# A change to a kernel

A Trainium2 kernel in Tile. Each change is traced through the code before it is run; then its result is given, and at the end why.

## The inputs

The reference program's inputs, by name, type and shape:

~~~text
L0_attn_x: float32 [1, 2048, 128]
L0_attn_Wq: float32 [128, 128]
L0_attn_bq: float32 [128]
L0_attn_Wk: float32 [128, 128]
L0_attn_bk: float32 [128]
L0_attn_Wv: float32 [128, 128]
L0_attn_bv: float32 [128]
L0_attn_Wo: float32 [128, 128]
L0_attn_bo: float32 [128]
L0_ffn_router_w: float32 [16, 128]
L0_ffn_gate_up_proj: float32 [16, 128, 256]
L0_ffn_down_proj: float32 [16, 128, 128]
L0_ffn_shared_gate_w: float32 [512, 128]
L0_ffn_shared_up_w: float32 [512, 128]
L0_ffn_shared_down_w: float32 [128, 512]
L0_c: float32 [1, 128]
L0_wmod: float32 [128, 768]
L1_attn_Wk: float32 [128, 16]
L1_attn_Wv: float32 [128, 16]
L1_attn_Wq: float32 [8, 128, 16]
L1_attn_Wp: float32 [128, 128]
L1_attn_bp: float32 [128]
L1_ffn_W_r: float32 [128, 128]
L1_ffn_W_k: float32 [128, 128]
L1_ffn_W_v: float32 [128, 128]
L1_ffn_mu_r: float32 [128]
L1_ffn_mu_k: float32 [128]
L1_c: float32 [1, 128]
L1_wmod: float32 [128, 768]
~~~

## The kernel

This version passes the check below. Parts that the changes do not touch are left out, as marked.

~~~python
import math
from contextlib import ExitStack
import concourse.bass as bass
import concourse.tile as tile
from concourse import mybir
from concourse.ap import dram_disjoint_views
from concourse.masks import make_identity
from concourse._compat import with_exitstack
F32 = mybir.dt.float32
F32R = mybir.dt.float32r
I32 = mybir.dt.int32
U32 = mybir.dt.uint32
AF = mybir.ActivationFunctionType
ALU = mybir.AluOpType
AX = mybir.AxisListType
PSUM = bass.MemoryType.PSUM
P = 128
T = 2048
NT = T // P
QB = 512
NB = T // QB
TB = QB // P
H0, D0 = 16, 8
H1, D1 = 8, 16
NE = 16
NS = 4
SLOTS = NT + NE - 1
CLEAR = 4
LEAD = 8
W = 32
HG = P // W
RT = 64
VW = 9
MASKED = -2.0 ** 100
LOWEST = -3.0e38
V_BQ, V_BK, V_BO, V_C0, V_C1, V_BP, V_MUR, V_MUK, NV = 0, 1, 2, 3, 4, 5, 6, 7, 8
@with_exitstack
def two_layers(ctx: ExitStack, tc: tile.TileContext, a: dict, out: bass.AP):
    nc = tc.nc
    const = ctx.enter_context(tc.tile_pool(name="const", bufs=1))
    ident = const.tile([P, P], F32, name="ident")
    make_identity(nc, ident)
    eps = const.tile([P, 1], F32, name="eps")
    nc.gpsimd.memset(eps, 1e-5)
    def load(name, shape, eng, src=None):
        t = const.tile(shape, F32, name=name + "_sb", tag=name)
        eng.dma_start(out=t, in_=a[name] if src is None else src)
        return t
    x = const.tile([P, NT, P], F32, name="x")
    xv = a["x"].rearrange("(t p) c -> p t c", p=P)
    def load_x(b, eng):
        eng.dma_start(out=x[:, b * TB:(b + 1) * TB, :], in_=xv[:, b * TB:(b + 1) * TB, :])
    load_x(0, nc.sync)
    vec = load("vec", [P, NV], nc.scalar)
    load_x(1, nc.scalar)
    wmod = [load("wmod0", [P, 6 * P], nc.sync)]
    load_x(2, nc.sync)
# ... lines 58 to 63 stand in the diff
    wo0 = load("wo0", [P, P], nc.sync)
    wr0 = load("wr0", [P, NE], nc.sync)
    wsg = load("wsg", [P, NS * P], nc.sync)
    wsu = load("wsu", [P, NS * P], nc.sync)
    wsd = load("wsd", [P, NS, P], nc.sync)
    wk1 = load("wk1", [P, P], nc.sync)
    wv1 = load("wv1", [P, W], nc.sync)
    wq1 = load("wq1", [P, P], nc.sync)
    wq1s = load("wq1s", [P, 4, P], nc.sync)
    wo1 = load("wo1", [P, P], nc.sync)
    wfr = load("wfr", [P, P], nc.sync)
    wfk = load("wfk", [P, P], nc.sync)
    wfv = load("wfv", [P, P], nc.sync)
    def vcol(i, n=1):
        return vec[:, i:i + n]
    last_rows = const.tile([P, 1], F32, name="last_rows")
    nc.vector.tensor_reduce(last_rows, ident[:, 31::32], AX.X, ALU.add)
    mods = []
    sg = const.tile([P, 2], F32, name="sg")
    sc = const.tile([P, 2], F32, name="sc")
    def modulation(layer, ps):
        if layer == 0:
            nc.scalar.activation(sg, vcol(V_C0, 2), AF.Sigmoid)
            nc.vector.tensor_mul(sc, sg, vcol(V_C0, 2))
        for j in range(6):
            nc.tensor.matmul(ps[:, j:j + 1], wmod[layer][:, j * P:(j + 1) * P],
                             sc[:, layer:layer + 1], start=True, stop=True)
        m = const.tile([P, 6], F32, name=f"mod{layer}", tag=f"mod{layer}")
        nc.vector.tensor_copy(m, ps[:, :6])
        for j in (1, 4):
            nc.vector.tensor_scalar_add(m[:, j:j + 1], m[:, j:j + 1], 1.0)
        mods.append(m)
    def gates(layer):
        for j in (2, 5):
            g = mods[layer][:, j:j + 1]
            sign = const.tile([P, 1], F32, name=f"sign{layer}{j}", tag=f"sign{layer}{j}")
            nc.vector.tensor_scalar(sign, g, 0.0, 2.0, ALU.is_ge, ALU.mult)
            nc.vector.tensor_scalar_add(sign, sign, -1.0)
            mag = const.tile([P, 1], F32, name=f"mag{layer}{j}", tag=f"mag{layer}{j}")
            nc.vector.scalar_tensor_tensor(mag, g, -1.0, g, ALU.mult, ALU.max)
            nc.vector.tensor_scalar_max(mag, mag, 0.25)
            nc.vector.tensor_mul(g, sign, mag)
    later = const.tile([P, QB], F32, name="later")
    nc.gpsimd.memset(later, 0.0)
    nc.gpsimd.affine_select(out=later, in_=later, compare_op=ALU.is_ge, fill=MASKED,
                            base=QB - P, pattern=[[-1, QB]], channel_multiplier=1)
    low = const.tile([P, 2, 2], F32, name="low")
    for i, at in enumerate((ident.rearrange("p (r c) -> p r c", c=4)[:, :, 2:4],
# ... lines 112 to 117 stand in the diff
    nc.gpsimd.memset(blank, 0.0)
    iota = const.tile([P, 32], F32, name="iota")
    nc.gpsimd.iota(iota, pattern=[[P, 32]], base=0, channel_multiplier=0,
                   allow_small_or_imprecise_dtypes=True)
    at = [const.tile([P, NE], F32, name=f"at{b}") for b in range(NB + 1)]
    nc.gpsimd.iota(at[0], pattern=[[T, NE]], base=0, channel_multiplier=0,
                   allow_small_or_imprecise_dtypes=True)
    earlier = const.tile([P, NE, NE], F32, name="earlier")
    nc.gpsimd.memset(earlier, float(P))
    nc.gpsimd.affine_select(out=earlier, in_=earlier, compare_op=ALU.is_gt, fill=0.0,
                            base=0, pattern=[[1, NE], [-1, NE]], channel_multiplier=0)
    ones_f = const.tile([P, P], F32, name="ones_f")
    nc.gpsimd.memset(ones_f, 1.0)
    ones_r = const.tile([P, P], F32R, name="ones_r")
    nc.scalar.copy(ones_r, ones_f)
    nc.gpsimd.affine_select(out=ones_f, in_=ones_f, compare_op=ALU.is_gt, fill=0.0,
                            base=0, pattern=[[1, P]], channel_multiplier=-1)
    before_r = const.tile([P, P], F32R, name="before_r")
    nc.scalar.copy(before_r, ones_f)
    rank = const.tile([P, NE], F32, name="rank")
    for e in range(NE):
        nc.gpsimd.memset(rank[:, e:e + 1], float(NE - e))
    def layernorm_T(hT, off, scale, shift, tagp):
        with tc.tile_pool(name=tagp + "_s", bufs=1) as one, \
                tc.tile_pool(name=tagp + "_w", bufs=4) as wp, \
                tc.tile_pool(name=tagp + "_p", bufs=4, space=PSUM) as pp:
# ... lines 144 to 151 left out
            for b in range(NB):
                ps = pp.tile([P, QB], F32, name=f"{tagp}ps{b}", tag="ps")
                for i in range(TB):
                    t = b * TB + i
                    xn = wp.tile([P, P], F32, name=f"{tagp}xn{t}", tag="xn")
                    nc.vector.tensor_scalar(xn, x[:, t, :], mv[:, t, 0:1], rstd[:, t:t + 1],
                                            ALU.subtract, ALU.mult)
                    nc.tensor.transpose(ps[:, i * P:(i + 1) * P], xn, ident)
                nc.scalar.activation(hT[:, off + b * QB:off + (b + 1) * QB], ps, AF.Identity,
                                     bias=shift, scale=scale)
    lnp = ctx.enter_context(tc.tile_pool(name="lnp", bufs=2))
# ... lines 163 to 182 left out
    def normal(b, name, mv, rstd):
        xn = lnp.tile([P, TB, P], F32, name=name + "xn", tag="xn")
# ... lines 185 to 188 left out
    def turn_normal(ps, xn, dst, scale, shift):
        for i in range(TB):
            nc.tensor.transpose(ps[:, i * P:(i + 1) * P], xn[:, i, :], ident)
        nc.scalar.activation(dst, ps, AF.Identity, bias=shift, scale=scale)
    def add_to_x(b, t, ps):
        for i in range(TB):
            nc.tensor.transpose(ps[:, i * P:(i + 1) * P], t[:, i * P:(i + 1) * P], ident)
        xb = x[:, b * TB:(b + 1) * TB, :]
        nc.vector.tensor_tensor(xb, xb, ps.rearrange("p (t c) -> p t c", c=P), ALU.add)
    def split(ps, bias, hi, lo):
        if bias is None:
            nc.scalar.copy(hi, ps)
            nc.vector.tensor_tensor(lo, ps, hi.bitcast(F32), ALU.subtract)
        else:
            nc.scalar.activation(hi, ps, AF.Identity, bias=bias)
            nc.vector.scalar_tensor_tensor(lo, ps, bias, hi.bitcast(F32), ALU.add, ALU.subtract)
    def pair_rows(pool, name, nst):
        t = pool.tile([P, nst], F32, name=name)
        for k in range(nst):
            at = ident.rearrange("p (g w) -> p g w", w=RT)[:, :, 2 * k:2 * k + 2]
            nc.vector.tensor_reduce(t[:, k:k + 1], at, AX.XY, ALU.add)
        return t
    def stack(dst, halves, order, queues, step=4):
        for c in range(4):
            eng = queues[c % len(queues)]
            eng.dma_start(out=dst[c::step].bitcast(F32), in_=halves[order[c]].bitcast(F32))
    def stacked(ps, wS, h, side, tmp, dst):
        nc.tensor.matmul(ps, wS, h, start=True, stop=True)
        nc.scalar.activation(tmp, ps, AF.Copy, scale=low[:, side, 1:2])
        nc.vector.scalar_tensor_tensor(dst, ps, low[:, side, 0:1], tmp.bitcast(F32),
                                       ALU.mult, ALU.add)
    def fold_gate(pool, ps, wo, bo, ga, name):
# ... lines 221 to 223 left out
        for i, v in enumerate((ga, bg)):
            nc.tensor.matmul(ps[:, i * P:(i + 1) * P], v.to_broadcast([P, P]), ident,
                             start=True, stop=True)
        nc.vector.tensor_tensor(wog, wo, ps[:, :P], ALU.mult)
        rows = pool.tile([P, P], F32, name=name + "bgrows")
        nc.scalar.copy(rows, ps[:, P:2 * P])
        return wog, rows
    def add_rows(b, rows):
        xb = x[:, b * TB:(b + 1) * TB, :]
        nc.gpsimd.tensor_tensor(xb, xb, rows.unsqueeze(1).to_broadcast([P, TB, P]), ALU.add)
    def attention(layer, hT, ngrp, dk, scale, causal, kvp, begin, prepare, wq, bq, folded, ended,
                  last, spare=()):
        L = f"a{layer}"
        step = RT // dk
        fused = step > 4
        lag = int(causal)
        S = P // RT
        nst = HG // S
        nrow = S * dk
        with ExitStack() as s:
            qp = s.enter_context(tc.tile_pool(name=L + "q", bufs=2))
            ep = s.enter_context(tc.tile_pool(name=L + "e", bufs=5 + lag))
            op = s.enter_context(tc.tile_pool(name=L + "o", bufs=2))
            ps_s = s.enter_context(tc.tile_pool(name=L + "ps", bufs=3, space=PSUM))
            ps_v = s.enter_context(tc.tile_pool(name=L + "pv", bufs=1, space=PSUM))
            banks = [ps_v.tile([P, QB], F32, name=f"{L}bank{i}", tag=f"bank{i}") for i in range(2)]
            weighing = -1
            def other_bank():
                return banks[(weighing + 1) % 2]
# ... lines 253 to 259 stand in the diff
                ones = kvp.tile([P, nst, P], F32R, name=L + "ones")
                nc.gpsimd.tensor_copy(ones, ones_rows.unsqueeze(2).to_broadcast([P, nst, P]))
            masked = kvp.tile([P, QB], F32, name=L + "masked") if causal else None
            negmax = []
            for i in range(2):
                t = kvp.tile([P, TB, P], F32, name=f"{L}nm{i}", tag=f"nm{i}")
                nc.gpsimd.memset(t, 0.0)
                negmax.append(t)
            units = [(b, grp) for b in range(NB) for grp in range(ngrp)]
            attended = {}
            def project_q(b):
                if b in qS:
                    return
                ps = other_bank()
                nc.tensor.matmul(ps, wq, hT[:, b * QB:(b + 1) * QB], start=True, stop=True)
                hi = kvp.tile([P, QB], F32R, name=f"{L}qh{b}", tag="qh")
                lo = kvp.tile([P, QB], F32R, name=f"{L}ql{b}", tag="ql")
                split(ps, bq, hi, lo)
                t = stacks[b % 2] if fused else kvp.tile([P, P // dk // S, QB], F32R,
                                                         name=f"{L}qS{b}", tag=f"qS{b % 2}")
                if fused and b == 1:
                    nc.gpsimd.memset(t.bitcast(F32), 0.0)
                for st in range(P // dk // S):
                    if fused and b >= 2:
                        nc.sync.dma_start(out=t[31::32, st, :].bitcast(F32), in_=zeros)
                    rows = slice(st * nrow, (st + 1) * nrow)
                    stack(t[:, st, :], (hi[rows], lo[rows]), (0, 0, 1, 1),
                          (nc.sync,), step)
                qS[b] = t
            def first_pass(u):
                b, grp = units[u]
                pm = qp.tile([P, TB, HG, NB], F32, name=f"{L}mx{u}", tag="mx")
                nkb = b + 1 if causal else NB
                def step(i, kb, pair):
                    own = causal and kb == b
                    n = (i + 1) * P if own else QB
                    ps = ps_s.tile([P, 2, QB], F32, name=f"{L}p1_{u}_{i}_{kb}_{pair}", tag="s")
                    for j in range(2):
                        g = 2 * pair + j
                        st, r = grp * nst + g // S, RT * (g % S)
                        nc.tensor.matmul(ps[:, j, :n], qS[b][r:r + RT, st, i * P:(i + 1) * P],
                                         kS(st)[r:r + RT, kb * QB:kb * QB + n],
                                         start=True, stop=True)
                    if not own:
                        nc.vector.tensor_reduce(pm[:, i, 2 * pair:2 * pair + 2, kb], ps,
                                                AX.X, ALU.max)
                    for j in range(2 if own else 0):
                        g = 2 * pair + j
                        nc.vector.tensor_tensor_reduce(
                            masked[:, :n], ps[:, j, :n], later[:, QB - n:], 1.0, LOWEST,
                            ALU.add, ALU.max, pm[:, i, g, kb:kb + 1])
                def largest():
                    nx = qp.tile([P, TB, HG], F32, name=f"{L}nx{u}", tag="nx")
                    nc.vector.tensor_reduce(nx, pm[:, :, :, :nkb], AX.X, ALU.max, negate=True)
                    nm = negmax[u % 2]
                    if fused:
                        parts = [(nm[:, :, :nm_rows].rearrange("p t (g w) -> p t g w", w=2), nx)]
                    else:
                        parts = [(nm.rearrange("p t (g w) -> p t g w", w=RT)[:, :, :, 2 * k:],
                                  nx[:, :, k * S:(k + 1) * S]) for k in range(nst)]
# ... lines 320 to 322 left out
                def turn():
                    nm = negmax[u % 2]
                    mT = qp.tile([nm_rows, QB], F32R, name=f"{L}mT{u}", tag="mT")
                    ps = other_bank()
                    for i in range(TB):
                        nc.tensor.transpose(ps[:, i * P:(i + 1) * P], nm[:, i, :], ident)
                    nc.scalar.copy(mT, ps[:nm_rows])
                    if fused:
                        for k in range(nst):
                            nc.sync.dma_start(
                                out=qS[b][31::32, grp * nst + k, :].bitcast(F32),
                                in_=mT[2 * S * k:2 * S * (k + 1), :].bitcast(F32))
# ... lines 335 to 340 stand in the diff
                b, grp = units[u]
                nk = TB * (b + 1) if causal else NT
                av = banks[u % 2]
                held = {}
                def first_query(kt):
                    return (kt - TB * b) * P if causal and kt >= TB * b else 0
                def score(kt, pair):
                    own = causal and kt >= TB * b
                    q0 = first_query(kt)
                    ps = ps_s.tile([P, 2, QB], F32, name=f"{L}p2_{u}_{kt}_{pair}", tag="s")
                    for j in range(2):
                        g = 2 * pair + j
                        st, r = grp * nst + g // S, RT * (g % S)
                        nc.tensor.matmul(ps[:, j, q0:], kS(st)[r:r + RT, kt * P:(kt + 1) * P],
                                         qS[b][r:r + RT, st, q0:], start=True, stop=fused)
                    assert u in shift
                    for j in range(0 if fused else 2):
                        g = 2 * pair + j
                        r = RT * (g % S)
                        nc.tensor.matmul(ps[:, j, q0:], ones[r:r + RT, g // S, :],
                                         shift[u][r:r + RT, q0:],
                                         start=False, stop=True)
                    e = ep.tile([P, 2, QB], F32, name=f"{L}e_{u}_{kt}_{pair}", tag="e")
                    nc.scalar.activation(e[:, :, q0:], ps[:, :, q0:], AF.Exp, scale=scale)
                    if own:
                        nc.gpsimd.affine_select(
                            out=e[:, :, q0:q0 + P], in_=e[:, :, q0:q0 + P],
                            compare_op=ALU.is_ge, fill=0.0, base=0,
                            pattern=[[0, 2], [1, P]], channel_multiplier=-1)
                    held[kt, pair] = e
                def weigh(kt, c0, c1):
                    nonlocal weighing
                    weighing = u
                    c0 = max(c0, first_query(kt))
                    for g in range(HG):
                        if c0 < c1:
                            nc.tensor.matmul(av[g * W:(g + 1) * W, c0:c1], vA(kt, grp * HG + g),
                                             held[kt, g // 2][:, g % 2, c0:c1],
                                             start=(kt == 0 and c0 == 0), stop=(kt == nk - 1),
                                             skip_group_check=True)
                def steps():
                    for kt in range(nk):
                        for half in range(2):
                            score(kt, 1 - half)
                            yield
                            if len(weights) > lag:
                                weights.pop(0)()
                        for half in range(2):
                            weights.append(lambda kt=kt, half=half: weigh(
                                kt, half * QB // 2, (half + 1) * QB // 2))
                    last = weights.pop()
                    weights.append(lambda: (last(), late.extend(normalise(u, av))))
                return steps()
            def normalise(u, av):
# ... lines 395 to 397 left out
                    attended[b] = op.tile([P, TB, P // dk, dk], F32, name=f"{L}on{b}", tag="on")
                on = attended[b]
                def divide():
                    ps = other_bank()
                    for i in range(TB):
                        nc.tensor.transpose(ps[:, i * P:(i + 1) * P], o[:, i * P:(i + 1) * P],
                                            ident)
                    pv = ps.rearrange("p (t g w) -> p t g w", t=TB, w=W)
                    r = op.tile([P, TB, HG], F32, name=f"{L}r{u}", tag="r")
                    nc.vector.reciprocal(r, pv[:, :, :, dk])
                    nc.vector.tensor_tensor(
                        on[:, :, grp * HG:(grp + 1) * HG, :], pv[:, :, :, :dk],
                        r.unsqueeze(3).to_broadcast([P, TB, HG, dk]), ALU.mult)
                def turn_back():
                    ps = other_bank()
                    for i in range(TB):
                        nc.tensor.transpose(ps[:, i * P:(i + 1) * P],
                                            on[:, i].rearrange("p h d -> p (h d)"), ident)
                    onT = op.tile([P, QB], F32, name=f"{L}onT{b}", tag="onT")
                    nc.scalar.copy(onT, ps)
                    attended[b] = onT
                def project():
                    ps = other_bank()
                    for i in range(TB):
                        nc.tensor.matmul(ps[:, i * P:(i + 1) * P],
                                         attended[b][:, i * P:(i + 1) * P], folded[0],
                                         start=True, stop=True)
                    xb = x[:, b * TB:(b + 1) * TB, :]
# ... lines 426 to 432 stand in the diff
                for u in range(len(units)):
                    b, grp = units[u]
                    if grp == 0 and b == 0:
                        project_q(0)
                    for i, step in enumerate(first_pass(u)):
                        if fused and (grp, i) == (1, LEAD + 4) and b + 1 < NB:
                            project_q(b + 1)
                        if not fused and (grp, i) == (0, 1) and b + 1 < NB:
                            ready.extend(prepare(b + 1, other_bank))
                            ready.append(lambda b=b: project_q(b + 1))
                        step()
                        if ready:
                            ready.pop(0)()
                        yield
                    while grp == ngrp - 1 and ready:
                        ready.pop(0)()
            ends, total = [], 0
            for b, grp in units:
                total += TB * (b + 1 if causal else NB) * HG // 2
                ends.append(total)
            ahead, at = all_first(), 0
            def look_ahead(upto):
                nonlocal at
                while True:
                    if turns:
                        turns[0][0] += 1
                        if turns[0][0] > 2:
                            turns.pop(0)[1]()
                    if at >= min(upto, total):
                        break
                    next(ahead)
                    at += 1
            look_ahead(ends[0] + LEAD)
            for u in range(len(units)):
                steps = second_pass(u)
                size = ends[u] - (ends[u - 1] if u else 0)
                more = ends[u + 1] - ends[u] if u + 1 < len(units) else 0
                for n in range(1, size + 1):
                    next(steps)
                    look_ahead(ends[u] + LEAD + more * n // size)
                    if n == size:
                        next(steps, None)
                    if n == LEAD and u + 1 == len(units):
                        late.extend(ended(other_bank))
                    if spare and u >= 2 and n % 4 == 2:
                        spare.pop(0)()
                    if late and (n % 2 == 1 or u + 1 == len(units)):
                        late.pop(0)()
            while weights:
                weights.pop(0)()
            assert not spare
            for piece in last(late, other_bank, ps_s, ep):
                piece()
    hpool = ctx.enter_context(tc.tile_pool(name="hpool", bufs=1))
# ... lines 487 to 495 stand in the diff
                                tag="stats")
                mv = wp.tile([P, TB, nc.vector.BN_AGGR_DIM], F32, name=f"ln0mv{b}", tag="mv")
                for i in range(TB):
                    nc.vector.bn_stats(stats[:, i, :], x[:, b * TB + i, :])
                    nc.vector.bn_aggr(mv[:, i, :], stats[:, i, :])
                rstd = wp.tile([P, TB], F32, name=f"ln0rstd{b}", tag="rstd")
                nc.scalar.activation(rstd, mv[:, :, 1], AF.Sqrt, bias=eps)
                got[b] = mv, rstd
            def end(b):
# ... lines 505 to 514 stand in the diff
                end(b)
    a0 = ctx.enter_context(ExitStack())
    pool = a0.enter_context(tc.tile_pool(name="a0kv", bufs=1))
# ... lines 518 to 540 stand in the diff
                nc.tensor.matmul(ps[:, j, :], wk0, hT[:, b * QB:(b + 1) * QB],
# ... lines 542 to 568 stand in the diff
    mine = const.tile([P, NT, NE], F32R, name="mine")
    row = const.tile([P, NT], F32, name="row")
    row_i = const.tile([P, NT], I32, name="row_i")
    sent = dram_disjoint_views(a["sent"], NT)
    def route(b, bank, parts=False):
        got = []
        cols = slice(HOFF + b * QB, HOFF + (b + 1) * QB)
        ts = slice(b * TB, (b + 1) * TB)
        def choose():
            ps = bank()[:, :TB * NE].rearrange("p (t e) -> p t e", e=NE)
            for i in range(TB):
                lo = HOFF + b * QB + i * P
                nc.tensor.matmul(ps[:, i, :], h1[:, lo:lo + P], wr0, start=True, stop=True)
            nc.vector.tensor_reduce(top[:, ts], ps, AX.X, ALU.max)
            r = lnp.tile([P, TB, NE], F32, name=f"ranked{b}", tag="ranked")
            best = lnp.tile([P, TB], F32, name=f"best{b}", tag="best")
            nc.vector.tensor_tensor(r, ps, top[:, ts].unsqueeze(2).to_broadcast([P, TB, NE]),
                                    ALU.is_equal)
            nc.vector.tensor_tensor(r, r, rank.unsqueeze(1).to_broadcast([P, TB, NE]), ALU.mult)
            nc.vector.tensor_reduce(best, r, AX.X, ALU.max)
            nc.vector.tensor_tensor(mine[:, ts, :], r,
                                    best.unsqueeze(2).to_broadcast([P, TB, NE]), ALU.is_equal)
            nc.scalar.activation(topsig[:, ts], top[:, ts], AF.Tanh, scale=0.5)
            nc.vector.tensor_scalar(topsig[:, ts], topsig[:, ts], 0.5, 0.5, ALU.mult, ALU.add)
        def place(bank=bank):
# ... lines 594 to 596 left out
            for i in range(TB):
                t = b * TB + i
                nc.tensor.matmul(ps[:, i + 1:, :], ones_r,
                                 mine[:, t:t + 1, :].to_broadcast([P, TB - i, NE]),
                                 start=False, stop=(i == TB - 1), skip_group_check=True)
            r = lnp.tile([P, TB, NE], F32, name=f"place{b}", tag="ranked")
            nc.vector.tensor_tensor(r, ps[:, :TB, :],
                                    at[b].unsqueeze(1).to_broadcast([P, TB, NE]), ALU.add)
            nc.vector.tensor_tensor(r, r, mine[:, ts, :].bitcast(F32), ALU.mult)
            nc.vector.tensor_reduce(row[:, ts], r, AX.X, ALU.add)
            nc.vector.tensor_copy(row_i[:, ts], row[:, ts])
            nc.vector.tensor_tensor(at[b + 1], at[b], ps[:, TB, :], ALU.add)
        def turn_rows(ps):
            for i in range(TB):
                lo = HOFF + b * QB + i * P
                nc.tensor.transpose(ps[:, i * P:(i + 1) * P], h1[:, lo:lo + P], ident)
            return ps
        def send(ps):
            hs = lnp.tile([P, TB, P], F32, name=f"hs{b}", tag="xn")
            nc.vector.tensor_tensor(hs, ps.rearrange("p (t c) -> p t c", c=P),
                                    topsig[:, ts].unsqueeze(2).to_broadcast([P, TB, P]), ALU.mult)
            for i in range(TB):
                t = b * TB + i
                nc.gpsimd.indirect_dma_start(
                    out=sent[t], in_=hs[:, i, :], in_offset=None,
                    out_offset=bass.IndirectOffsetOnAxis(ap=row_i.bitcast(U32)[:, t:t + 1],
                                                         axis=0))
        if parts:
            return ([lambda: got.extend(moments(b, f"ln1{b}")),
                     lambda: got.append(normal(b, f"ln1{b}", *got)),
                     lambda: turn_normal(bank(), got[2], h1[:, cols], m[:, 4:5], m[:, 3:4]),
# ... lines 628 to 633 left out
    def fold0(bank):
# ... lines 635 to 639 left out
        wog, rows = fold_gate(pool, bank, wo0, vcol(V_BO), m[:, 2:3], "a0")
# ... lines 641 to 644 left out
    def clear(n):
        rows = a["sent"].rearrange("(n p r) c -> n p r c", p=P, r=CLEAR)
# ... lines 647 to 681 left out
    def last0(late, bank, ps_s, ep):
        ordered.enter_context(tc.manual_schedule(engines={
            mybir.EngineType.PE, mybir.EngineType.DVE, mybir.EngineType.Activation}))
        divide, turn_back, project = late
        banks = [ps_s.tile([P, 2, QB], F32, name=f"s0ps{i}", tag="s") for i in range(3)]
# ... lines 687 to 706 left out
        def add():
# ... lines 708 to 721 left out
    hT = h1[:, HOFF:]
    a1 = ctx.enter_context(ExitStack())
    pool1 = a1.enter_context(tc.tile_pool(name="a1kv", bufs=1))
    yx = pool1.tile([P, NT, P], F32, name="yx")
    h2 = pool1.tile([P, T], F32, name="hT2")
    kS1 = pool1.tile([P, T], F32R, name="kS1")
    vA1 = pool1.tile([P, NT, W], F32, name="vA1")
    qS1 = pool1.tile([P, 4, QB], F32R, name="a1qS0", tag="qS0")
    with ExitStack() as s:
# ... lines 731 to 735 left out
        wp = s.enter_context(tc.tile_pool(name="moe", bufs=3))
# ... lines 737 to 740 left out
        sums, waiting = {}, []
# ... lines 742 to 794 left out
        slots = rp.tile([P, NT, NE], F32, name="slots")
        nc.vector.tensor_tensor(slots, mine.bitcast(F32),
                                here.unsqueeze(1).to_broadcast([P, NT, NE]), ALU.mult)
        slot = rp.tile([P, NT], F32, name="slot")
# ... lines 799 to 825 left out
        def down(q):
# ... lines 827 to 833 left out
            nc.vector.tensor_tensor(y[:, :n, :],
                                    ps[:, :n * P].rearrange("p (j f) -> p j f", f=P),
                                    gb.unsqueeze(1).to_broadcast([P, n, P]), ALU.mult)
# ... lines 837 to 849 left out
        for t in range(NT):
            nc.gpsimd.indirect_dma_start(
                out=yx[:, t, :], out_offset=None, in_=a["y_rows"],
                in_offset=bass.IndirectOffsetOnAxis(ap=slot_i.bitcast(U32)[:, t:t + 1], axis=0))
        m = mods[1]
        tmp = [pool1.tile([P, QB], F32R, name=f"a1tmp{i}") for i in range(2)]
        nc.gpsimd.memset(vA1[:, :, D1:D1 + 1], 1.0)
        nc.gpsimd.memset(vA1[:, :, D1 + 1:], 0.0)
        def ready1(b, bank):
# ... lines 859 to 861 left out
            def add():
                added = nc.vector.tensor_tensor(x[:, ts, :], x[:, ts, :], yx[:, ts, :], ALU.add)
# ... lines 864 to 866 left out
            def values():
                ps = bank()[:, :TB * W].rearrange("p (t w) -> p t w", w=W)
                for i in range(TB):
                    lo = b * QB + i * P
                    nc.tensor.matmul(ps[:, i, :], h2[:, lo:lo + P], wv1, start=True, stop=True)
                nc.vector.tensor_copy(vA1[:, ts, :D1], ps[:, :, :D1])
            def keys():
                stacked(bank(), wk1, h2[:, cols], 1, tmp[b % 2], kS1[:, cols])
                add_rows(b, folded1[1])
            return [add,
                    lambda: got.append(normal(b, f"ln2{b}", *got)),
                    lambda: turn_normal(bank(), got[2], h2[:, cols], m[:, 1:2], m[:, 0:1]),
                    keys, values]
        def bank():
            return pt.tile([P, QB], F32, name="a1bank", tag="t")
        pieces = ready1(0, bank)
        values = pieces.pop()
        for st in range(4):
            pieces.append(lambda st=st: stacked(bank(), wq1s[:, st, :], h2[:, :QB], 0,
                                                tmp[(st + 1) % 2], qS1[:, st, :]))
        pieces.insert(-2, values)
        for n in range(len(shared)):
            shared_step()
        while waiting:
            shared_down()
        for piece in pieces:
# ... lines 893 to 899 stand in the diff
    nc.gpsimd.memset(h[:, 0:HOFF], 0.0)
    layernorm_T(h, HOFF, m[:, 4:5], m[:, 3:4], "ln3")
    ov = out.rearrange("(t p) c -> p t c", p=P)
    with ExitStack() as s:
        rp = s.enter_context(tc.tile_pool(name="mixc", bufs=1))
        wp = s.enter_context(tc.tile_pool(name="mix", bufs=2))
        pp = s.enter_context(tc.tile_pool(name="mixp", bufs=2, space=PSUM))
        rest = rp.tile([P, 2], F32, name="rest")
        nc.vector.tensor_scalar(rest, vcol(V_MUR, 2), -1.0, 1.0, ALU.mult, ALU.add)
        for b in range(NB):
            now = h[:, HOFF + b * QB:HOFF + (b + 1) * QB]
            before = h[:, HOFF - 1 + b * QB:HOFF - 1 + (b + 1) * QB]
            mixed = []
            for i in range(2):
                t = wp.tile([P, QB], F32, name=f"mt{b}{i}", tag=f"mt{i}")
                nc.scalar.activation(t, now, AF.Copy, scale=vcol(V_MUR + i))
                y = wp.tile([P, QB], F32, name=f"my{b}{i}", tag=f"my{i}")
                nc.vector.scalar_tensor_tensor(y, before, rest[:, i:i + 1], t, ALU.mult, ALU.add)
                mixed.append(y)
            pr = pp.tile([P, QB], F32, name=f"pr{b}", tag="pr")
            nc.tensor.matmul(pr, wfr, mixed[0], start=True, stop=True)
            pk = pp.tile([P, QB], F32, name=f"pk{b}", tag="pk")
            nc.tensor.matmul(pk, wfk, mixed[1], start=True, stop=True)
            r = wp.tile([P, QB], F32, name=f"r{b}", tag="r")
            nc.scalar.activation(r, pr, AF.Sigmoid)
            k = wp.tile([P, QB], F32, name=f"k{b}", tag="k")
            nc.vector.tensor_scalar_max(k, pk, 0.0)
            k2 = wp.tile([P, QB], F32, name=f"k2{b}", tag="k2")
            nc.gpsimd.tensor_tensor(k2, k, k, ALU.mult)
            pv = pp.tile([P, QB], F32, name=f"pv{b}", tag="pv")
            nc.tensor.matmul(pv, wfv, k2, start=True, stop=True)
            t = wp.tile([P, QB], F32, name=f"ft{b}", tag="ft")
            nc.vector.tensor_tensor(t, r, pv, ALU.mult)
            nc.gpsimd.tensor_scalar_mul(t, t, m[:, 5:6])
            add_to_x(b, t, pp.tile([P, QB], F32, name=f"px{b}", tag="px"))
            nc.sync.dma_start(out=ov[:, b * TB:(b + 1) * TB, :], in_=x[:, b * TB:(b + 1) * TB, :])
def _laid_out(i):
    import numpy as np
    f = np.float32
    def column(v):
        return np.asarray(v, f).reshape(-1, 1)
    a = {}
    a["x"] = np.asarray(i["L0_attn_x"], f).reshape(T, P)
    cols = [i["L0_attn_bq"], i["L0_attn_bk"], i["L0_attn_bo"], i["L0_c"], i["L1_c"],
            i["L1_attn_bp"], i["L1_ffn_mu_r"], i["L1_ffn_mu_k"]]
    a["vec"] = np.concatenate([column(v) for v in cols], axis=1)
    a["wmod0"] = np.asarray(i["L0_wmod"], f)
# ... lines 947 to 952 stand in the diff
    bv = np.ones((H0, VW), f)
    bv[:, :D0] = np.asarray(i["L0_attn_bv"], f).reshape(H0, D0)
    a["bv0"] = bv.reshape(H0 * VW)
    a["wo0"] = np.asarray(i["L0_attn_Wo"], f).T
    a["wr0"] = np.asarray(i["L0_ffn_router_w"], f).T
    a["gate_up"] = np.asarray(i["L0_ffn_gate_up_proj"], f)
    a["down"] = np.asarray(i["L0_ffn_down_proj"], f)
    a["wsg"] = np.asarray(i["L0_ffn_shared_gate_w"], f).T
    a["wsu"] = np.asarray(i["L0_ffn_shared_up_w"], f).T
    a["wsd"] = np.asarray(i["L0_ffn_shared_down_w"], f).T.reshape(NS, P, P).transpose(1, 0, 2)
    a["wq1"] = np.asarray(i["L1_attn_Wq"], f).transpose(1, 0, 2).reshape(P, H1 * D1)
    wq = a["wq1"].reshape(P, 4, P // 4)
    a["wq1s"] = np.repeat(wq, 4, axis=2)
    wk = np.repeat(np.asarray(i["L1_attn_Wk"], f), 4, axis=1)
    a["wk1"] = np.concatenate([wk, wk], axis=1)
    wv1 = np.zeros((P, W), f)
    wv1[:, :D1] = np.asarray(i["L1_attn_Wv"], f)
    a["wv1"] = wv1
    a["wo1"] = np.asarray(i["L1_attn_Wp"], f)
    a["wfr"] = np.asarray(i["L1_ffn_W_r"], f).T
    a["wfk"] = np.asarray(i["L1_ffn_W_k"], f).T
    a["wfv"] = np.asarray(i["L1_ffn_W_v"], f).T
    return {k: np.ascontiguousarray(v) for k, v in a.items()}
def kernel(**inputs):
# ... lines 977 to 983 left out
    for k, n in (("sent", (NE + 1) * T), ("y_rows", SLOTS * P)):
        aps[k] = nc.dram_tensor(k, (n, P), F32, kind="Internal").ap()
    out = nc.dram_tensor("out_0", (T, P), F32, kind="ExternalOutput").ap()
# ... lines 987 to 989 left out
    return r.results[0]["out_0"].reshape(1, T, P)
~~~

## The check

Each version is built for the chip and then run in the instruction-level simulator with its race detector on. The run must end, and the outputs must be finite and agree with the reference within bounds. A version can fail by a data race, a semaphore race, a deadlock, NaN or inf, wrong values, a read of memory that it has not written, or a refusal by the build. The simulator fills memory that was never written with NaN and refuses most reads of bytes that still belong to an earlier tile. Tile gives a tile its slot at its first write; tiles of one tag take their slots in the order in which the code first writes them, while other ready work may be reordered; a deadlock over slots is found when the kernel is built. The race detector takes semaphore waits and drains, with what follows from them, as order. Queue order serves between TensorE's matmuls and transposes, except in the row-tile case below; on another engine it does not order a compute instruction's write after an earlier compute instruction's read, whatever the distance. It also counts as data races, when nothing orders them, two engines on one PSUM bank and 32-partition quadrant, reads included; two matmuls from different row tiles of one tiling mode into one bank and quadrant; and two Pool instructions in which different Q7 cores both read or both write the same 16 partitions, the cores being counted from each operand's start partition. A wait on an engine's compute instruction covers its earlier compute instructions. Most reads of SBUF or PSUM bytes last written under another tensor's name are refused, padding included.

## Change 1, to the kernel above

~~~diff
--- before.py
+++ after.py
@@ -58,14 +58,20 @@
     load_x(3, nc.scalar)
     wk0 = load("wk0", [P, P], nc.scalar)
     wq0 = load("wq0", [P, P], nc.scalar)
+    wsu = const.tile([P, NS * P], F32, name="wsu_sb")
+    wsd = const.tile([P, NS, P], F32, name="wsd_sb")
+    wsg = const.tile([P, NS * P], F32, name="wsg_sb")
+    nc.sync.dma_start(out=wsu[:1, :], in_=a["bs0"][:, :4 * P])
+    nc.sync.dma_start(out=wsg[:1, :], in_=a["bs0"][:, 4 * P:])
+    nc.scalar.dma_start(out=wsd.rearrange("p k c -> p (k c)"), in_=a["ws0"])
+    ws0 = wsd.rearrange("p (i s) c -> p i s c", i=2)
+    bs0 = wsu[:1, :].rearrange("p (i s c) -> p i s c", i=2, s=2)
+    ones_row = wsg[:1, :]
     wv0 = load("wv0", [P, H0 * VW], nc.sync)
     bv0 = load("bv0", [P, H0 * VW], nc.sync, a["bv0"].partition_broadcast(P))
     wmod.append(load("wmod1", [P, 6 * P], nc.sync))
     wo0 = load("wo0", [P, P], nc.sync)
     wr0 = load("wr0", [P, NE], nc.sync)
-    wsg = load("wsg", [P, NS * P], nc.sync)
-    wsu = load("wsu", [P, NS * P], nc.sync)
-    wsd = load("wsd", [P, NS, P], nc.sync)
     wk1 = load("wk1", [P, P], nc.sync)
     wv1 = load("wv1", [P, W], nc.sync)
     wq1 = load("wq1", [P, P], nc.sync)
@@ -112,6 +118,11 @@
                             ident.rearrange("p (r c) -> p r c", c=2)[:, :, 1:2])):
         nc.vector.tensor_reduce(low[:, i, 0:1], at, AX.XY, ALU.add)
         nc.vector.tensor_scalar(low[:, i, 1:2], low[:, i, 0:1], -2.0, 1.0, ALU.mult, ALU.add)
+    low0 = const.tile([P, 2, 2], F32, name="low0")
+    for i, at in enumerate((ident.rearrange("p (r c) -> p r c", c=8)[:, :, 2:4],
+                            ident.rearrange("p (r c) -> p r c", c=8)[:, :, 1:4:2])):
+        nc.vector.tensor_reduce(low0[:, i, 0:1], at, AX.XY, ALU.add)
+        nc.vector.tensor_scalar(low0[:, i, 1:2], low0[:, i, 0:1], -2.0, 1.0, ALU.mult, ALU.add)
     zeros = const.tile([4, QB], F32, name="zeros")
     nc.gpsimd.memset(zeros, 0.0)
     blank = const.tile([P, P], F32, name="blank")
@@ -253,7 +264,7 @@
             stacks = [kvp.tile([P, P // dk // S, QB], F32R, name=f"{L}qS{i}", tag=f"qS{i}")
                       for i in range(2 if fused else 0)]
             qS = {}
-            kS, vA, qS[0] = begin(ep, ps_s, stacks)
+            kS, vA, qS[0], ready = begin(ep, ps_s, banks, stacks)
             nm_rows = 2 * HG if fused else P
             if not fused:
                 ones_rows = pair_rows(kvp, L + "onerows", nst)
@@ -335,6 +346,9 @@
                     shift[u] = mT
                 steps = [(lambda i=i, kb=kb, pair=pair: step(i, kb, pair))
                          for i in range(TB) for kb in range(nkb) for pair in range(HG // 2)]
+                if fused and u == 0:
+                    steps = [(lambda i=i, kb=kb, pair=pair: step(i, kb, pair))
+                             for kb in range(nkb) for i in range(TB) for pair in range(HG // 2)]
                 last = steps.pop()
                 return steps + [lambda: (last(), largest(), turns.append([0, turn]))]
             def second_pass(u):
@@ -426,7 +440,7 @@
                     nc.vector.tensor_tensor(xb, xb, ps.rearrange("p (t c) -> p t c", c=P), ALU.add)
                 nc.scalar.copy(o, av)
                 return [divide, turn_back, project] if grp == ngrp - 1 else [divide]
-            shift, late, turns, weights, ready = {}, [], [], [], []
+            shift, late, turns, weights = {}, [], [], []
             if not folded:
                 late.append(lambda: folded.extend(fold0(other_bank())))
             def all_first():
@@ -487,9 +501,8 @@
     HOFF = 4
     h = hpool.tile([P, HOFF + T], F32, name="hT0", tag="hT")
     hT = h[:, HOFF:]
-    def first_norm():
-        with tc.tile_pool(name="ln0", bufs=2) as wp, \
-                tc.tile_pool(name="ln0p", bufs=2, space=PSUM) as pp:
+    def first_norm(banks):
+        with tc.tile_pool(name="ln0", bufs=2) as wp:
             got = {}
             def start(b):
                 stats = wp.tile([P, TB, nc.vector.BN_STATS_DIM], F32, name=f"ln0stats{b}",
@@ -505,10 +518,12 @@
                 mv, rstd = got.pop(b)
                 nc.vector.reciprocal(rstd, rstd)
                 xn = normal(b, f"ln0{b}", mv, rstd)
-                turn_normal(pp.tile([P, QB], F32, name=f"ln0ps{b}", tag="ps"), xn,
+                turn_normal(banks[b % 2], xn,
                             hT[:, b * QB:(b + 1) * QB], mods[0][:, 1:2], mods[0][:, 0:1])
             start(0)
-            modulation(0, pp.tile([P, 6], F32, name="mod_ps", tag="mod_ps"))
+            for i in range(3):
+                nc.tensor.matmul(banks[0], ident, later, start=True, stop=True)
+            modulation(0, banks[1])
             for b in range(NB):
                 if b + 1 < NB:
                     start(b + 1)
@@ -518,23 +533,45 @@
     kS0 = pool.tile([P, H0 * RT // P, T], F32R, name="kS0", tag="kS")
     def fill(st):
         nc.scalar.activation(kS0[:, st, :], last_rows.to_broadcast([P, T]), AF.Copy)
-    for st in range(2):
-        fill(st)
-    first_norm()
-    m = mods[0]
-    def begin0(ep, pp, stacks):
+    m = None
+    def begin0(ep, pp, banks, stacks):
+        nonlocal m
         nst = H0 * RT // P
         kS = kS0
-        nc.gpsimd.memset(stacks[0].bitcast(F32), 0.0)
+        nc.gpsimd.memset(stacks[0][:, 2:, :].bitcast(F32), 0.0)
         vA = pool.tile([P, NT, (H0 - 1) * VW + W], F32, name="vA0", tag="vA")
         nc.gpsimd.memset(vA[:, :, H0 * VW:], 0.0)
+        def biased(i, name):
+            ps = pp.tile([P, 2, QB], F32, name=name, tag="s")
+            for st in range(2):
+                nc.tensor.matmul(ps[:, st, :], bs0[:, i, st, :], ones_row, start=True, stop=False)
+            return ps
+        def first_stacks(i, b, ps, dst):
+            for st in range(2):
+                nc.tensor.matmul(ps[:, st, :], ws0[:, i, st, :], hT[:, b * QB:(b + 1) * QB],
+                                 start=False, stop=True)
+            tmp = ep.tile([P, 2, QB], F32, name=f"a0tmp{i}{b}", tag="e").bitcast(F32R)
+            nc.scalar.activation(tmp, ps, AF.Copy, scale=low0[:, i, 1:2])
+            nc.vector.scalar_tensor_tensor(dst, ps, low0[:, i, 0:1], tmp.bitcast(F32),
+                                           ALU.mult, ALU.add)
+        def first_keys(b):
+            first_stacks(1, b, biased(1, f"ks{b}"), kS[:, :2, b * QB:(b + 1) * QB])
+        def load_shared():
+            for n, t in (("wsg", wsg), ("wsu", wsu), ("wsd", wsd)):
+                nc.sync.dma_start(out=t, in_=a[n])
+        two = [biased(0, "qs0"), biased(1, "ks0")]
+        first_norm(banks)
+        m = mods[0]
+        first_stacks(0, 0, two[0], stacks[0][:, :2, :])
+        first_stacks(1, 0, two[1], kS[:, :2, :QB])
         qhi = pool.tile([P, QB], F32R, name="a0qh0", tag="qh")
         qlo = pool.tile([P, QB], F32R, name="a0ql0", tag="ql")
-        ps = pp.tile([P, 2, QB], F32, name="pq0", tag="s")
-        nc.tensor.matmul(ps[:, 0, :], wq0, hT[:, :QB], start=True, stop=True)
-        split(ps[:, 0, :], vcol(V_BQ), qhi, qlo)
         hi, lo = (stacks[1].rearrange("p s n -> p (s n)")[:, i * T:(i + 1) * T] for i in range(2))
-        for pair in range(NB // 2):
+        def queries():
+            ps = pp.tile([P, 2, QB], F32, name="pq0", tag="s")
+            nc.tensor.matmul(ps[:, 0, :], wq0, hT[:, :QB], start=True, stop=True)
+            split(ps[:, 0, :], vcol(V_BQ), qhi, qlo)
+        def keys(pair):
             ps = pp.tile([P, 2, QB], F32, name=f"pk{pair}", tag="s")
             for j in range(2):
                 b = 2 * pair + j
@@ -542,27 +579,29 @@
                                  start=True, stop=True)
             cols = slice(pair * 2 * QB, (pair + 1) * 2 * QB)
             split(ps.rearrange("p j n -> p (j n)"), vcol(V_BK), hi[:, cols], lo[:, cols])
-        for st in range(nst):
+        def others(st):
             rows = slice(st * 2 * D0, (st + 1) * 2 * D0)
-            queues = (nc.sync, nc.scalar) if st < 2 else (nc.sync,)
-            if st >= 2:
-                fill(st)
-            stack(kS[:, st, :], (hi[rows], lo[rows]), (0, 1, 0, 1), queues, RT // D0)
-            stack(stacks[0][:, st, :], (qhi[rows], qlo[rows]), (0, 0, 1, 1), queues, RT // D0)
-        for b in range(NB):
-            for pair in range(TB // 2):
-                ps = pp.tile([P, 2, QB], F32, name=f"pv{b}{pair}", tag="s")
-                for j in range(2):
-                    t = b * TB + 2 * pair + j
-                    nc.tensor.matmul(ps[:, j, :H0 * VW], hT[:, t * P:(t + 1) * P], wv0,
-                                     start=True, stop=True)
-                t = b * TB + 2 * pair
-                nc.vector.tensor_tensor(
-                    vA[:, t:t + 2, :H0 * VW], ps[:, :, :H0 * VW],
-                    bv0.unsqueeze(1).to_broadcast([P, 2, H0 * VW]), ALU.add)
-        gates(0)
+            stack(kS[:, st, :], (hi[rows], lo[rows]), (0, 1, 0, 1), (nc.sync,), RT // D0)
+            stack(stacks[0][:, st, :], (qhi[rows], qlo[rows]), (0, 0, 1, 1), (nc.sync,), RT // D0)
+        def values(b, pair):
+            ps = pp.tile([P, 2, QB], F32, name=f"pv{b}{pair}", tag="s")
+            for j in range(2):
+                t = b * TB + 2 * pair + j
+                nc.tensor.matmul(ps[:, j, :H0 * VW], hT[:, t * P:(t + 1) * P], wv0,
+                                 start=True, stop=True)
+            t = b * TB + 2 * pair
+            nc.vector.tensor_tensor(
+                vA[:, t:t + 2, :H0 * VW], ps[:, :, :H0 * VW],
+                bv0.unsqueeze(1).to_broadcast([P, 2, H0 * VW]), ALU.add)
+        pieces = ([lambda: first_keys(1), lambda: keys(0), lambda: first_keys(2), lambda: keys(1),
+                   lambda: (fill(2), first_keys(3)), lambda: (fill(3), queries())]
+                  + [lambda st=st: (others(st), fill(st + 2) if st + 2 < nst else None)
+                     for st in range(2, nst)]
+                  + [lambda b=b, pair=pair: values(b, pair)
+                     for b in range(NB) for pair in range(TB // 2)]
+                  + [lambda: gates(0), load_shared])
         return ((lambda st: kS[:, st, :]),
-                (lambda kt, head: vA[:, kt, head * VW:head * VW + W]), stacks[0])
+                (lambda kt, head: vA[:, kt, head * VW:head * VW + W]), stacks[0], pieces)
     h1 = hpool.tile([P, HOFF + T], F32, name="hT1", tag="hT")
     top = const.tile([P, NT], F32, name="top")
     topsig = const.tile([P, NT], F32, name="topsig")
@@ -893,7 +932,7 @@
             piece()
         ordered.close()
     attention(1, h2, H1 // HG, D1, float(P) ** -0.5, True, pool1,
-              lambda ep, pp, stacks: ((lambda st: kS1), (lambda kt, head: vA1[:, kt, :]), qS1),
+              lambda *_: ((lambda st: kS1), (lambda kt, head: vA1[:, kt, :]), qS1, []),
               ready1, wq1, None, folded1, lambda bank: [], lambda late, *_: late)
     a1.close()
     h = hpool.tile([P, HOFF + T], F32, name="hT3", tag="hT")
@@ -947,6 +986,14 @@
     a["wmod1"] = np.asarray(i["L1_wmod"], f)
     a["wq0"] = np.asarray(i["L0_attn_Wq"], f).T
     a["wk0"] = np.asarray(i["L0_attn_Wk"], f).T
+    ws = np.zeros((P, 2, 2, 2 * D0, RT // D0), f)
+    bs = np.zeros((1, 2, 2, 2 * D0, RT // D0), f)
+    for j, w in enumerate(("q", "k")):
+        ws[:, j, :, :, :4] = a[f"w{w}0"][:, :4 * D0].reshape(P, 2, 2 * D0, 1)
+        bs[:, j, :, :, :4] = np.asarray(i[f"L0_attn_b{w}"], f)[:4 * D0].reshape(2, 2 * D0, 1)
+    bs[:, 1].reshape(2, P)[:, 31::32] = 1.0
+    a["ws0"] = ws.reshape(P, 4 * P)
+    a["bs0"] = np.concatenate([bs.reshape(1, 4 * P), np.ones((1, QB), f)], axis=1)
     wv = np.zeros((H0, VW, P), f)
     wv[:, :D0] = np.asarray(i["L0_attn_Wv"], f).reshape(H0, D0, P)
     a["wv0"] = wv.reshape(H0 * VW, P).T
~~~

### Trace

1. The hunks in order.
- Loads: `wsu`, `wsd` and `wsg` become const tiles that first hold `bs0` (row 0 of `wsu`), a ones row (row 0 of `wsg`) and `ws0` (all of `wsd`). Their own loads leave this place.
- `low0` [128,2,2] is added.
- `begin` takes `banks` and also returns `ready`. The old empty `ready` goes.
- For `fused and u == 0`, the first-pass steps run with `kb` outermost.
- `first_norm` uses `banks` instead of its own PSUM pool, with three extra matmuls into `banks[0]`.
- `begin0`: `fill(0)` and `fill(1)` go; stacks 0 and 1 come from matmuls; keys, other stacks, values, gates and `load_shared` become 22 pieces.
- The layer 1 lambda returns an empty list. `_laid_out` gains `ws0` and `bs0`.

2. Do the host arrays fit the tiles? `ws` is (128,2,2,16,8), reshaped to (128,512). `wsd` viewed as "p (i s) c -> p i s c" has the same order. `bs0` is (1,1024): the first 512 go to `wsu[:1, :]`, the last 512 ones to `wsg[:1, :]`. `a["wq0"][:, :32].reshape(P, 2, 16, 1)` gives stack s the columns 16s to 16s+15, the rows the old `slice(st * 2 * D0, ...)` took. `bs[:, 1]` has a leading size of 1 and is contiguous, so its reshape is a view and the 1.0 lands. Shapes agree.

3. Does stack partition p hold what the DMAs put there? p = 8r + c. For c < 4 the weight column is that of row r; for c of 4 to 7 it is zero. Queries used order (0,0,1,1): low parts at c = 2,3, and `low0` index 0 sums `ident` over c in 2:4. Keys used (0,1,0,1): low at 1 and 3, and index 1 takes `1:4:2`. On a high row the factors are 0 and +1, so dst = round(ps). On a low row they are 1 and -1, so dst = ps - round(ps). This equals `split`.

4. Removing `fill` for stacks 0 and 1: who writes the ones at partitions 31::32? p = 31 is r = 3, c = 7, with zero weight and key bias 1.0. The matmul gives exactly 1, and the high path keeps 1. The query stack gets 0 there, as the first pass needs before `turn` writes the maxima. Every partition of `kS[:, :2, ...]` is written for b = 0 to 3. No byte of the removed fill or of the narrowed memset `stacks[0][:, 2:, :]` stays unwritten.

5. The accumulation: `biased` has start=True, stop=False with K = 1 into `ps[:, st, :]`; `first_stacks` has start=False, stop=True with K = 128. Can another start clear these bits? `ps` is [128,2,512] in F32, so each st is a whole 2 KiB bank. The tile keeps its slot until ACT and DVE have read it, so nothing else writes that bank. The Trainium skill's PSUM page says that a matmul without the first flag adds where the bit is set; the K = 1 matmul writes all 128 output partitions and 512 columns, so every bit is set.

6. Are the K = 1 and K = 128 matmuls different row tiles of one mode? The first starts at row 0 and the second spans all rows, so they are not two row positions of one tiling mode. For `qs0` and `ks0`, `hT` lies between them through ACT. For `first_keys(1)` only the queue stands between. The Trainium skill's TensorE page says that matmuls start and complete in program order. What stays open is only how the checker classes a K = 1 tile.

7. PSUM slots: tag "s" has bufs=3 of two banks, and `banks` takes two more, 8 in all. `two` holds two slots across `first_norm`, which asks for no "s" tile. Afterwards each piece allocates, writes and reads out its tile before the next. No cycle appears. "e" has five slots; the two temporaries are read at once by DVE and released.

8. `first_norm(banks)`: the three `later` matmuls write `banks[0]`, then block 0's transposes overwrite it on the same engine. `modulation` writes columns 0 to 5 of `banks[1]`, DVE copies them, and block 1's transposes follow under tracked dependencies on the same tile. Blocks 2 and 3 reuse the banks after ACT has read them. `turn` later takes `banks[0]`, also tracked.

9. Piece timing. The first pass of u = 0 has 4*4*2 = 32 steps, each popping one piece after it. Key block 1 is read from step 8; `first_keys(1)` pops after step 0. Block 2 is read from step 16 and its piece pops after step 2; block 3 from step 24, after step 4. `keys(0)`, `keys(1)` and `queries` are pieces 1, 3 and 5; `others(2)` is piece 6. `fill(2)` is piece 4, `fill(3)` piece 5, and `fill(st + 2)` comes two pieces before `others(st + 2)`, to `fill(7)` in `others(5)`. Values are pieces 12 to 19, `gates(0)` 20, `load_shared` 21. `look_ahead(ends[0] + LEAD)` runs 40 steps before the first `weigh`. All come before use.

10. `hi` and `lo` live in `stacks[1]`. `project_q(1)` clears it at grp 1, i = 12, after all of `others`. The write after read is tracked.

11. `load_shared` overwrites `ws0`, `bs0` and the ones row. The last reader is `first_keys(3)`, piece 4; the DMA is piece 21 and Tile makes it wait. `spare` starts at u >= 2 and layer 0 late work comes in second passes, so the visible order reaches true weights first. The shared-expert lines are left out.

12. `m` is None until `begin0` sets it by `nonlocal`. `fold0` runs from `late` in the second pass, after `gates(0)`. Lines 647 to 681, which might call `modulation(1)` ahead of attention, are left out.

13. SBUF growth: `low0` 32 bytes, plus ln0 now beside the attention pools, 2*(96+32+32) = 320. The visible layer 0 tiles: const 38496, hpool 8224, lnp 4992, a0kv 118240, attention 4736 + 20480 + 12416, ln0 320, together 207904 of about 212,800. That leaves about 4,900 for unseen tiles; growth is 352.

14. Operands: DVE's `scalar_tensor_tensor` has one PSUM input and one SBUF input, both at partition 0; Pool touches only SBUF; the new DMAs touch SBUF and DRAM only. All legal.

15. Weighing: no fault follows from the printed lines. The riskiest access is the reuse of `wsu`, `wsg` and `wsd`, closed by `load_shared` being last in `pieces`; next is the K = 1 accumulation, closed by private banks and program order. Small doubts are the tight SBUF sum and the omitted lines. The forecast is that the version will pass.

Verdict before the run: it passes the check (chance of passing: 77 in 100).

### Result

The version passed the check.

## Why change 1 passed

A near version deadlocked:

~~~text
DeadlockException: Deadlock detected!
Tile hT0_177 (needed by I-270, InstActivation from kernel.py::205) is waiting for a slot of tag 'hT' of pool 'hpool' (bufs=1); all of that tag's slots are held by hT1_81.
If the tiles on a line above must be live at the same time, raise bufs= for their tag or give some of them another tag.
  line 1030, in kernel: with tile.TileContext(nc) as tc:
~~~

From that version to this one (the hunks that bear on the fault; 2 others are left out):

~~~diff
--- before.py
+++ after.py
@@ -60,11 +59,13 @@
     wk0 = load("wk0", [P, P], nc.scalar)
     wq0 = load("wq0", [P, P], nc.scalar)
-    hpool = ctx.enter_context(tc.tile_pool(name="hpool", bufs=1))
-    h1 = hpool.tile([P, HOFF + T], F32, name="hT1", tag="hT")
-    nc.sync.dma_start(out=h1[:1, 4 * P:4 * P + QB + 4 * P], in_=a["bs0"])
-    nc.scalar.dma_start(out=h1[:, :4 * P], in_=a["ws0"])
-    ws0 = h1[:, :4 * P].rearrange("p (i s c) -> p i s c", i=2, s=2)
-    bs0 = h1[:1, 4 * P:8 * P].rearrange("p (i s c) -> p i s c", i=2, s=2)
-    ones_row = h1[:1, 8 * P:8 * P + QB]
+    wsu = const.tile([P, NS * P], F32, name="wsu_sb")
+    wsd = const.tile([P, NS, P], F32, name="wsd_sb")
+    wsg = const.tile([P, NS * P], F32, name="wsg_sb")
+    nc.sync.dma_start(out=wsu[:1, :], in_=a["bs0"][:, :4 * P])
+    nc.sync.dma_start(out=wsg[:1, :], in_=a["bs0"][:, 4 * P:])
+    nc.scalar.dma_start(out=wsd.rearrange("p k c -> p (k c)"), in_=a["ws0"])
+    ws0 = wsd.rearrange("p (i s) c -> p i s c", i=2)
+    bs0 = wsu[:1, :].rearrange("p (i s c) -> p i s c", i=2, s=2)
+    ones_row = wsg[:1, :]
     wv0 = load("wv0", [P, H0 * VW], nc.sync)
     bv0 = load("bv0", [P, H0 * VW], nc.sync, a["bv0"].partition_broadcast(P))
@@ -72,7 +73,4 @@
     wo0 = load("wo0", [P, P], nc.sync)
     wr0 = load("wr0", [P, NE], nc.sync)
-    wsg = load("wsg", [P, NS * P], nc.sync)
-    wsu = load("wsu", [P, NS * P], nc.sync)
-    wsd = load("wsd", [P, NS, P], nc.sync)
     wk1 = load("wk1", [P, P], nc.sync)
     wv1 = load("wv1", [P, W], nc.sync)
@@ -557,4 +557,7 @@
         def first_keys(b):
             first_stacks(1, b, biased(1, f"ks{b}"), kS[:, :2, b * QB:(b + 1) * QB])
+        def load_shared():
+            for n, t in (("wsg", wsg), ("wsu", wsu), ("wsd", wsd)):
+                nc.sync.dma_start(out=t, in_=a[n])
         two = [biased(0, "qs0"), biased(1, "ks0")]
         first_norm(banks)
@@ -597,7 +600,8 @@
                   + [lambda b=b, pair=pair: values(b, pair)
                      for b in range(NB) for pair in range(TB // 2)]
-                  + [lambda: gates(0)])
+                  + [lambda: gates(0), load_shared])
         return ((lambda st: kS[:, st, :]),
                 (lambda kt, head: vA[:, kt, head * VW:head * VW + W]), stacks[0], pieces)
+    h1 = hpool.tile([P, HOFF + T], F32, name="hT1", tag="hT")
     top = const.tile([P, NT], F32, name="top")
     topsig = const.tile([P, NT], F32, name="topsig")
~~~

The change needs space for `ws0`, `bs0` and the ones row before `first_norm` writes `hT`. It could most easily break over where that staging lives.

This version uses const tiles such as `wsd = const.tile([P, NS, P], F32, name="wsd_sb")`. Each has its own slot, which the kernel above already spent on the shared-expert weights. The staged weights are last read in `first_keys(3)`, piece 4. `load_shared`, piece 21, then rewrites the same tiles, and Tile orders those DMAs after the matmuls that read them.

The near version staged in `h1`, tag "hT" of `hpool` with bufs=1, by `nc.sync.dma_start(out=h1[:1, 4 * P:4 * P + QB + 4 * P], in_=a["bs0"])` and `nc.scalar.dma_start(out=h1[:, :4 * P], in_=a["ws0"])`. These early writes gave hT1 the only slot. hT1 is written and read again in `route`, which comes after the first write of hT0 in `first_norm`, so it cannot be released before hT0 needs the slot. Attention needs hT0, and hT0 waits for that slot. The message says this: "Tile hT0_177" waits and "all of that tag's slots are held by hT1_81".

Here the printed lines write hT0 first and `h1` only from `route`, so hT1 takes the slot after hT0's last read; `values` and the later `project_q` are among its readers. That a tile gets its slot at its first write comes from the check's text, and that hT1 still held it comes from the message; Tile releases a tile only after all its accesses. The deadlock gives no program for a chip; chip behaviour of the passing version is not run.

The trace in hindsight. Step 11 holds: the staged weights' last reader is piece 4 and the refill is piece 21. A count in step 7 is false: it names two temporaries of tag "e", but `first_stacks` is called five times and makes five; each is read by DVE within its own call, so no cycle follows. The counts hold: 22 pieces, 32 first-pass steps and 40 look-ahead steps. The trace never asked about the single "hT" slot that hT0 and hT1 share, the place where the near version broke. Step 13's 4992 for `lnp` includes 320 bytes for moments tiles in left-out lines. Steps 11 and 12 also stopped at left-out lines. The pass settles step 6's doubt on the K = 1 matmul, step 13's tight space and step 12's use of `m`.

To carry over. When a change stages early data in a tile that is needed again later, check whether its pool tag shares a slot with a tile first written in between: with bufs=1 the early write holds the slot until that later use ends.
